# A change to a kernel

A Trainium2 kernel in raw Bass. Each change is traced through the code before it is run; then its result is given, and at the end why.

## The inputs

From the reference program:

~~~python
kernel_name = 'mk_conv_preact_d4_conv_nchw128_r2_f963cf'
~~~

The reference program's inputs, by name, type and shape:

~~~text
x: float32 [16, 64, 64, 64]
L0_conv_experts: float32 [4, 64, 64, 3, 3]
L0_conv_bias: float32 [4, 64]
L0_conv_w1: float32 [32, 64]
L0_conv_b1: float32 [32]
L0_conv_w2: float32 [4, 32]
L0_conv_b2: float32 [4]
L1_conv_w_d: float32 [64, 64, 9]
L1_conv_b_d: float32 [64]
L1_conv_w_u: float32 [64, 64, 9]
L1_conv_b_u: float32 [64]
L1_conv_w_r: float32 [64, 64, 9]
L1_conv_b_r: float32 [64]
L1_conv_w_l: float32 [64, 64, 9]
L1_conv_b_l: float32 [64]
L2_conv_qk_w: float32 [128, 64]
L2_conv_qk_b: float32 [128]
L2_conv_lepe_w: float32 [64, 1, 3, 3]
L2_conv_lepe_b: float32 [64]
L3_conv_w_d: float32 [64, 64, 9]
L3_conv_b_d: float32 [64]
L3_conv_w_u: float32 [64, 64, 9]
L3_conv_b_u: float32 [64]
L3_conv_w_r: float32 [64, 64, 9]
L3_conv_b_r: float32 [64]
L3_conv_w_l: float32 [64, 64, 9]
L3_conv_b_l: float32 [64]
~~~

## The kernel

This version passes the check below. Parts that the changes do not touch are left out, as marked.

~~~python
from contextlib import ExitStack
import concourse.bass as bass
from concourse import mybir
P = 128
B, C, H, W = 16, 64, 64, 64
HALF = 64
J = 32
GROUPS = 32
KTAPS = 9
NBLK = 5
NB = B // 2
PADJ = 2
# ... lines 13 to 18 left out
AX_X = mybir.AxisListType.X
def semaphores(nc, ctx, tag):
    taken = []
    def sem(name):
        taken.append(nc.alloc_semaphore(name=f"{tag}_{name}"))
        return taken[-1]
# ... lines 25 to 29 left out
BLOCKS = J + 1
# ... lines 31 to 38 left out
class SweepWeights:
    def __init__(self, nc, ctx, tag):
        sb = lambda name, shape, dt=F32: ctx.enter_context(nc.sbuf_tensor(f"{tag}_{name}", shape, dt))
        self.raw = sb("w_raw", [P, 4, NBLK * P])
        self.bias = sb("bias", [P, 4])
        self.neg_bias = sb("neg_bias", [P, 4])
        sem = semaphores(nc, ctx, f"{tag}w")
        self.bias_in = sem("bias_in")
        self.loaded = [sem(f"loaded{k}") for k in range(4)]
def load_sweep_weights(sp, weights, w_blocks, biases):
    sp.dma_start(weights.raw[:, 0, :], w_blocks[:, 0, :]).then_inc(weights.loaded[0], 16)
    sp.dma_start(weights.bias[:, :], biases).then_inc(weights.bias_in, 16)
    for k in range(1, 4):
        sp.dma_start(weights.raw[:, k, :], w_blocks[:, k, :]).then_inc(weights.loaded[k], 16)
LOADS = 16
def sweeps(nc, ctx, S, weights, tag, fetch, final=None):
    def sb(name, shape, dt=F32):
        return ctx.enter_context(nc.sbuf_tensor(f"{tag}_{name}", shape, dt))
    sem = semaphores(nc, ctx, tag)
    w_raw, bias, neg_bias, loaded = weights.raw, weights.bias, weights.neg_bias, weights.loaded
# ... lines 59 to 63 left out
    conv = [ctx.enter_context(nc.psum_tensor(f"{tag}_conv{p}", [P, 512], F32)) for p in range(2)]
# ... lines 65 to 84 left out
    def quarter(hj, pw, ph):
        src = S[pw * HALF:(pw + 1) * HALF, bass.ds(hj * 2 + ph, 1), :, :].rearrange("p a j b -> p (a j) b")
        dst = S[ph * HALF:(ph + 1) * HALF, bass.ds(hj * 2 + 2, 2), :, :].rearrange("p q (j r) b -> p (q j) r b", r=2)[:, :, pw, :]
        return dst, src
    QUARTERS = [(0, 0), (1, 0), (0, 1), (1, 1)]
    with nc.Block() as block:
# ... lines 91 to 96 left out
        def _(act):
            def biased_row(k, i, p):
                act.wait_ge(hi_ready[p], turns_before(k, i) + 1)
                nc.scalar.activation(row_b[p][:, :, :], line(k, at_step(k, i), p), ACT.Identity,
                                     bias=bias[:, k:k + 1]).then_inc(row_b_ready[p], 1)
# ... lines 102 to 139 left out
        def _(pool):
            for k in range(1, 4):
                pool.wait_ge(w_hi_ready, k)
                nc.gpsimd.tensor_tensor(w_lo[:, k, :], w_raw[:, k, :], w_hi[:, k, :].bitcast(F32), ALU.subtract).then_inc(rest_ready, 1)
# ... lines 144 to 146 left out
        def _(dve):
            def split(p, row, turns):
                nc.vector.tensor_scalar(inner(x_hi[p]), row, 1.0, None, ALU.mult).then_inc(hi_ready[p], 1)
                dve.wait_ge(hi_ready[p], turns)
                nc.vector.tensor_tensor(inner(x_lo[p]), row, inner(x_hi[p]).bitcast(F32), ALU.subtract).then_inc(lo_ready[p], 1)
            def step(k, i, p):
                done = done_before(k, i)
                row = line(k, at_step(k, i), p)
                dve.wait_ge(row_b_ready[p], done + 1)
                dve.wait_ge(conv_done[p], done + 1)
                nc.vector.scalar_tensor_tensor(
                    out=row, in0=conv[p][:, 0:NB * J].rearrange("p (j b) -> p j b", b=NB),
                    scalar=neg_bias[:, k:k + 1], in1=row_b[p][:, :, :],
                    op0=ALU.max, op1=ALU.add).then_inc(new_ready[p], 1)
                dve.wait_ge(new_ready[p], done + 1)
                split(p, row, turns_before(k, i) + 2)
# ... lines 163 to 171 left out
            nc.vector.tensor_tensor(w_lo[:, 0, :], w_raw[:, 0, :], w_hi[:, 0, :].bitcast(F32), ALU.subtract).then_inc(w_ready, 1)
            dve.wait_ge(weights.bias_in, LOADS)
            nc.vector.tensor_scalar_mul(neg_bias[:, :], bias[:, :], -1.0).then_inc(b_ready, 1)
# ... lines 175 to 189 left out
        def _(pe):
            for k in range(4):
# ... lines 192 to 195 left out
                with pe.Fori(0, STEPS) as i:
                    turns = pe.snap(turns_before(k, i) + 1)
                    for p in range(2):
                        out = conv[p][:, 0:NB * J]
# ... lines 200 to 208 left out
                        mm.then_inc(conv_done[p], 1)
def wait_from(eng, sem, value):
    if not isinstance(value, int) or value > 0:
        eng.wait_ge(sem, value)
CH = 4
CB = J // CH
# ... lines 215 to 221 stand in the diff
class Chain:
    def __init__(self, eng, sem):
        self.eng, self.sem, self.count, self.offset = eng, sem, 0, 0
    def step(self, instruction):
        instruction.then_inc(self.sem, 1)
        self.count += 1
        self.eng.wait_ge(self.sem, self.offset + self.count)
    def carry(self, pause):
        self.eng.tensor_tensor(pause, pause, pause, ALU.mult).then_inc(self.sem, 1)
# ... lines 231 to 244 left out
def newton_rsqrt(eng, chain, out, guess, half_var, one_half, tmp, ready):
    for i in range(3):
        chain.step(eng.tensor_tensor(tmp, guess, guess, ALU.mult))
        chain.step(eng.tensor_tensor(tmp, tmp, half_var, ALU.mult))
        chain.step(eng.tensor_tensor(tmp, one_half, tmp, ALU.subtract))
        if i < 2:
            chain.step(eng.tensor_tensor(guess, guess, tmp, ALU.mult))
    eng.tensor_tensor(out, guess, tmp, ALU.mult).then_inc(ready, 1)
def rsqrt_guess(nc, chain, guess, half, var):
    chain.step(nc.vector.tensor_scalar(half.bitcast(I32), var.bitcast(I32), 1, None, ALU.logical_shift_right))
    chain.step(nc.vector.tensor_scalar(var, var, 0.5, None, ALU.mult))
    return nc.vector.tensor_scalar(guess.bitcast(I32), half.bitcast(I32), -1.0, float(0x5f3759df), ALU.mult, ALU.add)
TAPS = 3
WT = 2 * TAPS * P
SPLIT = 17
PARTS = ((0, SPLIT), (SPLIT, J))
def dyn_conv(nc, ctx, S, x_in, x1_out, experts, bias_k, w1, b1, w2, b2, group_avg, identity):
    def sb(name, shape, dt=F32):
        return ctx.enter_context(nc.sbuf_tensor(f"dc_{name}", shape, dt))
    sem = semaphores(nc, ctx, "dc")
    lo, hi = slice(0, HALF), slice(HALF, P)
    raw = [sb(f"raw{u}", [P, J, W]) for u in range(PER)]
    xz_hi = [sb(f"xz_hi{u}", [P, J + 1, WP], F32R) for u in range(2)]
    xz_lo = [sb(f"xz_lo{u}", [P, J + 1, WP], F32R) for u in range(2)]
    halves = lambda t: t.rearrange("p (b f) -> p b f", b=2)
    ex_rest = sb("ex", [P, KE - 1, WT])
    ex = [halves(S[:, 2 * J:2 * BLOCKS, :, :].rearrange("p q j b -> p (q j b)")[:, 0:WT])] + [halves(ex_rest[:, i, :]) for i in range(KE - 1)]
# ... lines 272 to 274 left out
    avg = sb("avg", [P, P])
    ones = sb("ones", [HID, P])
    w1s = sb("w1s", [P, HID])
    bn = sb("bn", [P, 2, CH, 6])
    small = sb("small", [P, 80])
    pause = small[:, 70:71]
    b1s, h, w2s, w2h = small[0:HID, 0:1], small[0:HID, 1:2], small[0:HID, 4:8], small[0:HID, 8:12]
    b2s, bks = small[:, 12:16], small[:, 16:20]
    logit, prob, alpha, bprod = small[:, 20:24], small[:, 24:28], small[:, 28:32], small[:, 32:36]
    top, total, beff, gmean = small[:, 36:37], small[:, 37:38], small[:, 38:39], small[:, 39:40]
    stat = [small[:, 40 + 4 * i:44 + 4 * i].rearrange("p (a b) -> p a b", a=2) for i in range(3)]
    mv, me, gs = stat
    sq = small[:, 52:54]
    var = small[:, 54:56]
    guess, sq_pool, three_halves = small[:, 64:66], small[:, 66:68], small[:, 68:70]
    res_affine = [small[:, 56 + 2 * u:58 + 2 * u] for u in range(2)]
    inp_affine = small[:, 60:62]
    minus_mean, weight = [small[:, 62 + u:63 + u] for u in range(2)], small[:, 72:76]
    with_input = [(lo, 0, P, lo), (hi, 1, P + HALF, hi)]
    conv = [ctx.enter_context(nc.psum_tensor(f"dc_conv{u}", [P, 512], F32)) for u in range(CH)]
    mixed = ctx.enter_context(nc.psum_tensor("dc_mixed", [P, 2, 512], F32))
    w_mix = mixed[:, :, 0:TAPS * P]
    group_ps, gate_ps = (ctx.enter_context(nc.psum_tensor(f"dc_{x}", [P, 512], F32)) for x in ("group", "gate"))
    group_ps = group_ps[:, 0:4].rearrange("p (a b) -> p a b", a=2)
    hid_ps, logit_ps = gate_ps[0:HID, 8:9], gate_ps[:, 0:KE]
    consts_in, ex_in, set_up = sem("consts_in"), sem("ex_in"), sem("set_up")
    raw_in = [sem(f"raw_in{u}") for u in range(PER)]
    x1_stored, s_done = sem("x1_stored"), sem("s_done")
# ... lines 303 to 308 stand in the diff
    hid_done, h_ready, w2h_ready = sem("hid_done"), sem("h_ready"), sem("w2h_ready")
    logit_done, logit_ready, prob_ready = sem("logit_done"), sem("logit_ready"), sem("prob_ready")
    dve_step, pool_step = sem("dve_step"), sem("pool_step")
    RES, INP = 0, 1
    def chunk(t, q):
        return t[:, q * CB:(q + 1) * CB, :].rearrange("p i w -> p (i w)")
# ... lines 315 to 319 left out
    def slot_move(n, u, parity, ph, pw):
        part = slice(ph * HALF, (ph + 1) * HALF)
        dst = S[pw * HALF:(pw + 1) * HALF, ph:2 * J:2, :, bass.ds(n, 1)].rearrange("p h w a -> p h (w a)")
        src = raw[u][part, :, :].rearrange("p i (w q) -> p q i w", q=2)[:, pw]
        return dst, src, res_affine[parity][part, 0:1], res_affine[parity][part, 1:2]
    def exists(n):
        return not isinstance(n, int) or n < B
    def walk(eng, sample, chain=None, per_turn=0, marks=None):
        sample(0, 0)
        sample(0, 1)
        with eng.Fori(0, TURNS) as t:
            if chain:
                chain.turn(t, per_turn)
            for k in range(2, 2 + PER):
# ... lines 334 to 340 left out
    with nc.Block() as block:
        @block.sync
        def _(sp):
            def load(n, u):
                for half in range(2):
                    sp.dma_start(raw[u][half * HALF:(half + 1) * HALF, :, :],
                                 x_in[bass.ds(n, 1), :, :, half, :].rearrange("a c i w -> (a c) i w")
                                 ).then_inc(raw_in[u], 16)
            def store(n, u):
# ... lines 350 to 356 stand in the diff
                    n = t * PER + u
                    store(n, u)
                    sp.wait_ge(x1_stored, n * 16 + 16)
                    sp.wait_ge(s_done, n * 4 + 4)
                    load(n + PER, u)
            for n in range(B - PER, B):
                store(n, n % PER)
            sp.wait_ge(x1_stored, 16 * B)
        @block.gpsimd
        def _(pool):
# ... lines 367 to 371 left out
            def sample(t, k):
                n = t * PER + k
                if exists(n + 1 if isinstance(n, int) else n):
                    rstd(n + 1, INP, inp_affine[:, 0:1])
                if not (isinstance(n, int) and n == 0):
# ... lines 377 to 380 left out
            rstd(0, INP, inp_affine[:, 0:1])
            walk(pool, sample, chain, PER * 2 * NEWTON_STEPS)
            rstd(B - 1, RES, res_affine[(B - 1) % 2][:, 0:1])
        @block.scalar
        def _(act):
            act.dma_start(avg[:, :], group_avg).then_inc(consts_in, 16)
            for half in range(2):
                act.dma_start(w1s[half * HALF:(half + 1) * HALF, :], w1).then_inc(consts_in, 16)
                act.dma_start(bks[half * HALF:(half + 1) * HALF, :], bias_k).then_inc(consts_in, 16)
            act.dma_start(b1s, b1.rearrange("(c a) -> c a", a=1)).then_inc(consts_in, 16)
# ... lines 391 to 398 stand in the diff
                if not isinstance(m, int) or m >= 2:
                    act.wait_ge(conv_done, m * CH - CH)
                for part in (lo, hi):
                    nc.scalar.activation(slots_of(xz_hi[k % 2], part, z), rows_of(raw[k % PER], part, z), ACT.Identity,
                                         bias=minus_mean[k % 2][part, :]).then_inc(hi_ready, 1)
            def evacuate(g, u_raw, q, n):
                act.wait_ge(conv_done, g + 1)
                act.wait_ge(beff_ready, n + 1)
                nc.scalar.activation(chunk(raw[u_raw], q), conv[q][:, :], ACT.Identity, bias=beff).then_inc(evac_done, 1)
            def hidden(m):
                act.wait_ge(hid_done, m + 1)
                nc.scalar.activation(h, hid_ps, ACT.Relu, bias=b1s, scale=0.5).then_inc(h_ready, 1)
# ... lines 411 to 454 stand in the diff
                pe.wait_ge(me_ready[c], n + 1)
                nc.tensor.matmul(group_ps[:, c, :], avg[:, :], me[:, c, :], start=True, stop=True).then_inc(group_done[c], 1)
            def hid(m):
                pe.wait_ge(gmean_ready, m + 1)
                nc.tensor.matmul(hid_ps, w1s[:, :], gmean, start=True, stop=True).then_inc(hid_done, 1)
            def logits(m):
                pe.wait_ge(w2h_ready, m + 1)
                nc.tensor.matmul(logit_ps, ones[:, :], w2h, start=True, stop=True).then_inc(logit_done, 1)
            def products(q, w, x, blk, first=False, last=False):
                for dw in range(TAPS):
                    at = (blk * TAPS + dw) * P
                    for j, part in enumerate(w):
                        mm = nc.tensor.matmul(conv[q][:, :], part[:, at:at + P], x[:, q * CB + blk:q * CB + blk + CB, dw:dw + W],
                                              start=(first and dw == j == 0), stop=(last and dw == TAPS - 1))
                return mm
            def products_high(n, q, u, blk):
                if blk == 0:
                    if q == 0:
                        pe.wait_ge(w_ready, n + 1)
                    if q % 2 == 0:
                        pe.wait_ge(hi_ready, n * 4 + (q + 2))
                    wait_from(pe, evac_done, n * CH + (q + 1 - CH))
                products(q, (w_hi[u], w_lo[u]), xz_hi[u], blk, first=(blk == 0))
            def products_low(n, q, u):
                if q % 2 == 0:
                    pe.wait_ge(lo_ready, n * 4 + (q + 2))
                products(q, (w_hi[u],), xz_lo[u], 0)
                products(q, (w_hi[u],), xz_lo[u], 1, last=True).then_inc(conv_done, 1)
# ... lines 483 to 506 stand in the diff
            hid(0)
            logits(0)
            walk(pe, sample)
            group(B - 1, RES)
        @block.vector
        def _(dve):
            chain = Chain(dve, dve_step)
            marks = {}
            def input_stats(t, k, q):
                if q == 0:
                    dve.wait_ge(raw_in[k % PER], t * 32 + 32 * (k // PER + 1))
                marks["input"] = chain.mark(nc.vector.bn_stats(bn[:, 1, q, :], chunk(raw[k % PER], q)))
# ... lines 519 to 522 left out
            def squares(c):
                one = slice(c, c + 1)
                chain.step(nc.vector.tensor_tensor(sq[:, one], mv[:, c, 0:1], mv[:, c, 0:1], ALU.mult))
                nc.vector.tensor_copy(me[:, c, 0:1], mv[:, c, 0:1])
                nc.vector.tensor_tensor(me[:, c, 1:2], sq[:, one], mv[:, c, 1:2], ALU.add).then_inc(me_ready[c], 1)
            def group_var(n, c, u):
# ... lines 529 to 531 left out
                if c == INP:
                    nc.vector.tensor_scalar(minus_mean[u % 2], gs[:, INP, 0:1], -1.0, None, ALU.mult).then_inc(mean_ready, 1)
                chain.step(nc.vector.tensor_tensor(sq[:, one], gs[:, c, 0:1], gs[:, c, 0:1], ALU.mult))
                chain.step(nc.vector.scalar_tensor_tensor(out=var[:, one], in0=gs[:, c, 1:2], scalar=GN_EPS, in1=sq[:, one],
                                                          op0=ALU.add, op1=ALU.subtract))
                rsqrt_guess(nc, chain, guess[:, one], sq[:, one], var[:, one]).then_inc(var_ready[c], 1)
            def result_affine(n, u):
                dve.wait_ge(rstd_ready[RES], n + 1)
                nc.vector.scalar_tensor_tensor(out=res_affine[u % 2][:, 1:2], in0=gs[:, RES, 0:1], scalar=-1.0,
                                               in1=res_affine[u % 2][:, 0:1], op0=ALU.mult,
                                               op1=ALU.mult).then_inc(affine_ready, 1)
            def gate_mean(m, u):
                dve.wait_ge(rstd_ready[INP], m + 1)
                nc.vector.tensor_scalar(gmean, mv[:, INP, 0:1], minus_mean[u % 2], inp_affine[:, 0:1],
                                        ALU.add, ALU.mult).then_inc(gmean_ready, 1)
            def gate_hidden(m):
                dve.wait_ge(h_ready, m + 1)
                nc.vector.tensor_scalar(w2h, w2s, h, None, ALU.mult).then_inc(w2h_ready, 1)
            def softmax_in(m):
                dve.wait_ge(logit_done, m + 1)
                chain.step(nc.vector.tensor_tensor(logit, logit_ps, b2s, ALU.add))
                chain.step(nc.vector.reduce_max(top, logit, AX_X))
                nc.vector.tensor_scalar(logit, logit, top, None, ALU.subtract).then_inc(logit_ready, 1)
            def mixing_weights(m):
# ... lines 556 to 568 stand in the diff
                        nc.vector.tensor_tensor(cell, cell, eye[part, cols], ALU.add).then_inc(w_mixed, 1)
            def low_weights(m, u):
                dve.wait_ge(w_hi_ready, m + 1)
                nc.vector.tensor_tensor(halves(w_lo[u][:, :]), w_mix, halves(w_hi[u][:, :]).bitcast(F32), ALU.subtract).then_inc(w_ready, 1)
            def remainder(m, k, z):
                dve.wait_ge(hi_ready, m * 4 + (2 * z + 2))
                for part in (lo, hi):
                    nc.vector.scalar_tensor_tensor(out=slots_of(xz_lo[k % 2], part, z), in0=rows_of(raw[k % PER], part, z),
                                                   scalar=minus_mean[k % 2][part, :], in1=slots_of(xz_hi[k % 2], part, z).bitcast(F32),
                                                   op0=ALU.add, op1=ALU.subtract).then_inc(lo_ready, 1)
            def result_stats(g, u_raw, q):
                dve.wait_ge(evac_done, g + 1)
                marks["result"] = chain.mark(nc.vector.bn_stats(bn[:, 0, q, :], chunk(raw[u_raw], q)))
            def effective_bias(u):
                chain.step(nc.vector.tensor_tensor(bprod, bks, alpha, ALU.mult))
                chain.step(nc.vector.reduce_sum(beff, bprod, AX_X))
                nc.vector.tensor_tensor(beff, beff, minus_mean[u % 2], ALU.subtract).then_inc(beff_ready, 1)
            def sample(t, k):
                n = t * PER + k
                first, last = isinstance(n, int) and n == 0, isinstance(n, int) and n == B - 1
# ... lines 589 to 603 stand in the diff
                if not last:
                    softmax_in(n + 1)
# ... lines 606 to 618 stand in the diff
                        input_stats(t, k + 2, q)
                    aggregate("input", INP)
                    squares(INP)
                result_stats(n * CH + 2, k % PER, 2)
            for t in xz_hi:
                nc.vector.memset(t[:, :, :].bitcast(F32), 0.0).then_inc(set_up, 1)
            nc.vector.memset(ones[:, :], 1.0).then_inc(set_up, 1)
            nc.vector.memset(three_halves, 1.5).then_inc(set_up, 1)
            nc.vector.memset(pause, 1.0).then_inc(set_up, 1)
            dve.wait_ge(set_up, 7)
            for q in range(CH):
                input_stats(0, 0, q)
            aggregate("input", INP)
            squares(INP)
            dve.wait_ge(consts_in, 9 * 16)
# ... lines 634 to 651 stand in the diff
            squares(RES)
# ... lines 653 to 660 stand in the diff
        self.source0, self.source1 = band0, band1
        self.band0 = ctx.enter_context(nc.sbuf_tensor("lp_band0", [P, W, P], F32))
        self.band1 = ctx.enter_context(nc.sbuf_tensor("lp_band1", [P, W, HALF], F32))
        self.loaded = semaphores(nc, ctx, "lpb")("loaded")
    def early_sync(self, sp):
        for g in range(4):
# ... lines 667 to 674 left out
def local_part(nc, ctx, S, bands, affine, x1, x2, group_avg, lepe_b):
    def sb(name, shape, dt=F32):
        return ctx.enter_context(nc.sbuf_tensor(f"lp_{name}", shape, dt))
    sem = semaphores(nc, ctx, "lp")
# ... lines 679 to 697 left out
    with nc.Block() as block:
        @block.sync
        def _(sp):
            def load(n):
                sp.dma_start(xr[n % RING][:, :, :].rearrange("p i w -> p (i w)"), x1[n]).then_inc(x1_in[n % RING], 16)
            for n in range(RING):
                load(n)
            for n in range(B):
# ... lines 706 to 709 left out
                if n >= 2 and n - 2 + RING < B:
                    sp.wait_ge(x2_stored[(n - 2) % RING], 32 * ((n - 2) // RING + 1))
                    sp.wait_ge(normed, n - 1)
                    load(n - 2 + RING)
# ... lines 714 to 724 left out
        def _(act):
            def normalise(n):
                act.wait_ge(affine_ready, n + 1)
                nc.scalar.activation(columns_of(S, n), xr[n % RING][:, :, :], ACT.Identity,
                                     bias=affine[:, n, 1:2], scale=affine[:, n, 0:1]).then_inc(normed, 1)
            def keep(p, w):
                g = p * W + w
                act.wait_ge(taps_done, g + 1)
                nc.scalar.activation(column(every, slice(0, J), w, p), taps[g % 4][:, 0:J * NB].rearrange("p (i b) -> p i b", b=NB),
                                     ACT.Identity, bias=lb[:, w:w + 1]).then_inc(taps_kept, 1)
# ... lines 735 to 747 left out
        def _(pe):
            def group(n):
                pe.wait_ge(me_ready, n + 1)
                nc.tensor.matmul(group_ps[:, 2 * n:2 * n + 2], avg[:, :], me[:, n, :], start=True, stop=True).then_inc(group_done, 1)
# ... lines 752 to 761 left out
            for n in range(NB + 1):
                group(n)
            pe.wait_ge(bands.loaded, 8 * 16)
            pe.wait_ge(normed, NB)
            for w in range(W):
                if w and w % GROUP_EVERY == 0 and w // GROUP_EVERY < NB:
                    group(NB + w // GROUP_EVERY)
# ... lines 769 to 773 left out
        def _(dve):
            chain = Chain(dve, dve_step)
            def front(n):
                x, u = xr[n % RING], n % 2
                dve.wait_ge(x1_in[n % RING], 16 * (n // RING + 1))
                nc.vector.tensor_tensor(x[:, :, :], x[:, :, :], columns_of(S, n), ALU.add).then_inc(x2_ready, 1)
# ... lines 780 to 783 left out
            def middle(n, mark):
# ... lines 785 to 787 left out
                chain.step(nc.vector.tensor_tensor(sq[:, n:n + 1], mv[:, n, 0:1], mv[:, n, 0:1], ALU.mult))
                nc.vector.tensor_copy(me[:, n, 0:1], mv[:, n, 0:1])
                nc.vector.tensor_tensor(me[:, n, 1:2], sq[:, n:n + 1], mv[:, n, 1:2], ALU.add).then_inc(me_ready, 1)
            def variance(n):
# ... lines 792 to 794 left out
                chain.step(nc.vector.tensor_tensor(sq[:, c], gs[:, n, 0:1], gs[:, n, 0:1], ALU.mult))
                chain.step(nc.vector.scalar_tensor_tensor(out=var[:, c], in0=gs[:, n, 1:2], scalar=GN_EPS, in1=sq[:, c],
                                                          op0=ALU.add, op1=ALU.subtract))
                rsqrt_guess(nc, chain, guess[:, c], sq[:, c], var[:, c]).then_inc(var_ready, 1)
            def shift(n):
                dve.wait_ge(rstd_ready, n + 1)
                nc.vector.scalar_tensor_tensor(out=affine[:, n, 1:2], in0=gs[:, n, 0:1], scalar=-1.0, in1=affine[:, n, 0:1],
                                               op0=ALU.mult, op1=ALU.mult).then_inc(affine_ready, 1)
# ... lines 803 to 805 left out
            for n in range(B + 2):
                if n < B:
                    mark = front(n)
                if n >= 2:
                    shift(n - 2)
# ... lines 811 to 816 left out
def attention(nc, ctx, S, affine, x2, x3, consts, rotations, wq_in, wk_in, bq_in, bk_in):
    def sb(name, shape, dt=F32):
        return ctx.enter_context(nc.sbuf_tensor(f"at_{name}", shape, dt))
    sem = semaphores(nc, ctx, "at")
# ... lines 821 to 841 left out
    small = sb("small", [P, 64])
    ks, minus, pause, three_halves = small[:, 0:1], small[:, 1:2], small[:, 2:3], small[:, 3:4]
    ksh = small[:, 20:36].rearrange("p (b i) -> p b i", b=4)
    mv, me, gs = small[:, 8:10], small[:, 10:12], small[:, 12:14]
    sq, var, guess, sq_pool = (small[:, 14 + i:15 + i] for i in range(4))
    out_affine = small[:, 18:20]
# ... lines 848 to 869 left out
    def walk(eng, body, chain=None, per_turn=0):
# ... lines 871 to 892 left out
    def is_first(m):
        return isinstance(m, int) and m == 0
    def before_last(m, ahead):
        return not isinstance(m, int) or m + ahead < B
    def slot_move(m, u, g, pw):
        dst = S[parts[pw], 0:2 * J, g * 16:(g + 1) * 16, bass.ds(m, 1)].rearrange("p h w a -> p h (w a)")
        src = res[u][parts[g], :, :].rearrange("p c (w q) -> p q c w", q=2)[:, pw]
        return dst, src, out_affine[parts[g], 0:1], out_affine[parts[g], 1:2]
    with nc.Block() as block:
        @block.sync
        def _(sp):
            def load_res(m, u):
                if not isinstance(m, int) or m >= 2:
# ... lines 906 to 910 left out
            def store_x3(m, u):
                sp.wait_ge(x3_ready, m * 4 + 4)
                for g in range(2):
                    for q in range(2):
                        dst = x3[bass.ds(m, 1), parts[q], :].rearrange("a p (i w) -> (a p) i w", i=J)[:, :, g * J:(g + 1) * J]
                        src = res[u][parts[g], :, :].rearrange("p (i q) w -> p q i w", q=2)[:, q]
                        sp.dma_start(dst, src).then_inc(x3_stored, 16)
# ... lines 918 to 944 left out
        def _(act):
            def normalise(m, u, z):
# ... lines 947 to 949 left out
                nc.scalar.activation(cells, cells, ACT.Identity, bias=affine[:, bass.ds(m, 1), 1:2].rearrange("p a b -> p (a b)"),
                                     scale=affine[:, bass.ds(m, 1), 0:1].rearrange("p a b -> p (a b)")).then_inc(g_ready, 1)
# ... lines 952 to 955 left out
            def k_exp(m, b):
                act.wait_ge(k_done, m * 4 + (b + 1))
                wait_from(act, kvh_done, m * 8 + (2 * b - 2))
                nc.scalar.activation(k[b % 2][:, :, :], tk_ps[b % 2][:, :].rearrange("p (i w) -> p i w", i=ROWS),
                                     ACT.Exp, bias=minus).then_inc(ke_ready, 1)
# ... lines 961 to 966 left out
            def keep_kvd(m, g):
                act.wait_ge(kvd_done, m * 2 + (g + 1))
                wait_from(act, out_done, m * 4)
                for a in range(2):
                    nc.scalar.activation(kvd[:, 8 * g:8 * g + 8, a, 0:W], out_ps[a].rearrange("p (i w) -> p i w", i=8),
                                         ACT.Identity, scale=sign).then_inc(kvd_ready, 1)
            def q_exp(m, c):
                act.wait_ge(q_done, m * 4 + (c + 1))
                wait_from(act, out_done, m * 4 + (c - 1))
                nc.scalar.activation(q[c % 2][:, :, :], q_ps[:, :].rearrange("p (i t) -> p i t", i=4), ACT.Exp, bias=minus).then_inc(qe_ready, 1)
            def to_slot(m, u, pw):
                act.wait_ge(affine_ready, m + 1)
                dst, src, scale, shift = slot_move(m, u, 1, pw)
                nc.scalar.activation(dst, src, ACT.Identity, bias=shift, scale=scale).then_inc(slot_act, 1)
            def body(m, u):
# ... lines 982 to 1012 left out
                if prev:
                    to_slot(m - 1, 1 - u, 0)
# ... lines 1015 to 1018 left out
                if prev:
                    to_slot(m - 1, 1 - u, 1)
# ... lines 1021 to 1039 left out
            for pw in range(2):
                to_slot(B - 1, 1, pw)
        @block.tensor
        def _(pe):
# ... lines 1044 to 1128 left out
            def group(m):
                pe.wait_ge(me_ready, m + 1)
                nc.tensor.matmul(group_ps, avg, me, start=True, stop=True).then_inc(group_done, 1)
            def body(m, u):
# ... lines 1133 to 1152 left out
                for b in range(2):
# ... lines 1154 to 1156 left out
                    if b == 0 and prev:
                        pe.wait_ge(km_ready, m + 1)
                        group(m - 1)
# ... lines 1160 to 1196 left out
            group(B - 1)
        @block.vector
        def _(dve):
# ... lines 1200 to 1206 left out
            def ks_sum(m, b):
                dve.wait_ge(kvh_ready, m * 8 + (2 * b + 2))
                nc.vector.tensor_tensor(ksh[:, b, :], kvh[b % 2][:, :, 0], kvh[b % 2][:, :, 2 * W + 1], ALU.add).then_inc(ks_read, 1)
            def keep_kvp(m):
# ... lines 1211 to 1213 left out
                nc.vector.reduce_sum(kvp[:, W:W + 1], ksh.rearrange("p b i -> p (b i)"), AX_X).then_inc(kvp_ready, 1)
            def weights(m):
# ... lines 1216 to 1218 left out
                nc.vector.tensor_tensor(dkv[:, :], kv_ps[:, 0:W], mask, ALU.mult).then_inc(dkv_ready, 1)
                chain.step(nc.vector.tensor_copy(ks, kv_ps[:, W:W + 1]))
                nc.vector.tensor_scalar(kvd[:, :, :, W:W + HEADS].rearrange("p i a h -> p (i a) h"),
                                        mask8.unsqueeze(1).to_broadcast([P, J, HEADS]), ks, None, ALU.mult).then_inc(km_ready, 1)
# ... lines 1223 to 1227 left out
            def result(m, u, c):
                dve.wait_ge(out_done, m * 4 + (c + 1))
                cells = both[:, :].rearrange("p (r f) -> p r f", r=2)[:, :, 0:4 * (W + HEADS)].rearrange("p r (i f) -> p r i f", i=4)
                chain.step(nc.vector.tensor_scalar(rz[:, :, :, :], cells[:, :, :, W:W + HEADS], 1e-6, None, ALU.add))
                chain.step(nc.vector.reciprocal(rz[:, :, :, :], rz[:, :, :, :]))
                wait_from(dve, y_turned, m * 4 + (c - 1))
                for r in range(2):
                    nc.vector.tensor_tensor(y[c % 2][:, :, r, :].rearrange("p i (h e) -> p i h e", e=HD),
                                            cells[:, r, :, 0:W].rearrange("p i (h e) -> p i h e", e=HD),
                                            rz[:, r, :, :].unsqueeze(3).to_broadcast([P, 4, HEADS, HD]), ALU.mult).then_inc(out_read, 1)
                dve.wait_ge(out_read, m * 8 + (2 * c + 2))
                local = columns_of(S, m).rearrange("p (r i) w -> p i r w", r=2)[:, 4 * c:4 * c + 4]
                nc.vector.tensor_tensor(y[c % 2][:, :, :, :], y[c % 2][:, :, :, :], local, ALU.add).then_inc(y_ready, 1)
            def finish(m, u, c):
# ... lines 1242 to 1245 left out
                nc.vector.tensor_tensor(columns, columns, turned_ps[:, :].rearrange("p (i c) -> p c i", i=8), ALU.add).then_inc(x3_ready, 1)
# ... lines 1247 to 1250 left out
            def stats():
# ... lines 1252 to 1254 left out
                chain.step(nc.vector.tensor_tensor(sq, mv[:, 0:1], mv[:, 0:1], ALU.mult))
                nc.vector.tensor_copy(me[:, 0:1], mv[:, 0:1])
                nc.vector.tensor_tensor(me[:, 1:2], sq, mv[:, 1:2], ALU.add).then_inc(me_ready, 1)
            def variance(m):
                dve.wait_ge(group_done, m + 1)
                chain.step(nc.vector.tensor_copy(gs, group_ps))
                chain.step(nc.vector.tensor_tensor(sq, gs[:, 0:1], gs[:, 0:1], ALU.mult))
                chain.step(nc.vector.scalar_tensor_tensor(out=var, in0=gs[:, 1:2], scalar=GN_EPS, in1=sq, op0=ALU.add, op1=ALU.subtract))
                rsqrt_guess(nc, chain, guess, sq, var).then_inc(var_ready, 1)
            def shift(m):
                dve.wait_ge(rstd_ready, m + 1)
                nc.vector.scalar_tensor_tensor(out=out_affine[:, 1:2], in0=gs[:, 0:1], scalar=-1.0, in1=out_affine[:, 0:1],
                                               op0=ALU.mult, op1=ALU.mult).then_inc(affine_ready, 1)
                dve.wait_ge(affine_ready, m + 1)
            def to_slot(m, u):
                for pw in range(2):
                    dst, src, scale, shift_ = slot_move(m, u, 0, pw)
                    nc.vector.tensor_scalar(dst, src, scale, shift_, ALU.mult, ALU.add).then_inc(slot_dve, 1)
            def body(m, u):
# ... lines 1274 to 1303 left out
                if prev:
                    shift(m - 1)
# ... lines 1306 to 1309 left out
                if prev:
                    to_slot(m - 1, 1 - u)
# ... lines 1312 to 1321 left out
            chain.step(nc.vector.tensor_scalar(b_raw[:, :, :], b_raw[:, :, :], 1.0, None, ALU.add))
            chain.step(nc.vector.tensor_copy(b_hi[:, :, :], b_raw[:, :, :]))
            chain.step(nc.vector.tensor_tensor(b_raw[:, :, :], b_raw[:, :, :], b_hi[:, :, :].bitcast(F32), ALU.subtract))
            chain.step(nc.vector.tensor_copy(b_lo[:, :, :], b_raw[:, :, :]))
            chain.step(nc.vector.tensor_tensor(b_low[:, :, :], b_raw[:, :, :], b_lo[:, :, :].bitcast(F32), ALU.subtract))
            chain.step(nc.vector.tensor_scalar(b_raw[:, :, :], b_hi[:, :, :].bitcast(F32), sel[0], None, ALU.mult))
            for part, pick in ((b_lo, sel[1]), (b_low, sel[2])):
                chain.step(nc.vector.scalar_tensor_tensor(out=b_raw[:, :, :], in0=part[:, :, :].bitcast(F32), scalar=pick,
                                                          in1=b_raw[:, :, :], op0=ALU.mult, op1=ALU.add))
# ... lines 1331 to 1378 left out
    for ph in range(2):
# ... lines 1380 to 1392 left out
class FinalSum:
    def __init__(self, nc, ctx, S, x3, out):
        self.nc, self.S, self.x3, self.out = nc, S, x3, out
        self.buf = [ctx.enter_context(nc.sbuf_tensor(f"fs_buf{u}", [P, J, PART], F32)) for u in range(BUFS)]
        sem = semaphores(nc, ctx, "fs")
# ... lines 1398 to 1403 left out
    def load(self, sp, item):
        if item >= BUFS:
            sp.wait_ge(self.stored[item % BUFS], 32 * (item // BUFS))
        src = self.x3[item % B].rearrange("p (i w) -> p i w", w=W)[:, :, self.columns(item)]
        sp.dma_start(self.buf[item % BUFS][:, :, :], src).then_inc(self.loaded[item % BUFS], 16)
# ... lines 1409 to 1413 left out
    def add(self, eng, item):
# ... lines 1415 to 1426 left out
    def early_pool(self, pool, new_ready, count):
        for p in range(2):
            pool.wait_ge(new_ready[p], count)
        for item in range(B):
            pool.wait_ge(self.loaded[item % BUFS], 16 * (item // BUFS + 1))
            self.add(self.nc.gpsimd, item).then_inc(self.early_summed, 1)
POOL_ITEMS = [item for item in range(B, ITEMS) if item % 3 == 2]
DVE_ITEMS = [item for item in range(B, ITEMS) if item % 3 != 2]
def final_sum(nc, final):
# ... lines 1436 to 1440 left out
    with nc.Block() as block:
# ... lines 1442 to 1453 left out
        def _(dve):
            for item in DVE_ITEMS:
                dve.wait_ge(final.loaded[item % BUFS], 16 * (item // BUFS + 1))
                final.add(nc.vector, item).then_inc(final.late_summed["dve"], 1)
        @block.gpsimd
        def _(pool):
            for item in POOL_ITEMS:
                pool.wait_ge(final.loaded[item % BUFS], 16 * (item // BUFS + 1))
                final.add(nc.gpsimd, item).then_inc(final.late_summed["pool"], 1)
def build(nc, a, out):
    x1 = nc.dram_tensor("x1_scratch", [B, P, J * W], F32, kind="Internal").ap()
    x2 = nc.dram_tensor("x2_scratch", [B, C, H, W], F32, kind="Internal").ap()
    x3 = nc.dram_tensor("x3_scratch", [B, P, J * W], F32, kind="Internal").ap()
    with ExitStack() as whole:
        S = whole.enter_context(nc.sbuf_tensor("S", [P, 2 * BLOCKS, J, B], F32))
# ... lines 1469 to 1477 left out
        affine = whole.enter_context(nc.sbuf_tensor("affine", [P, B, 2], F32))
# ... lines 1479 to 1530 left out
~~~

## The check

Each version is built for the chip and then run in the instruction-level simulator with its race detector on. The run must end, and the outputs must be finite and agree with the reference within bounds. A version can fail by a data race, a semaphore race, a deadlock, NaN or inf, wrong values, a read of memory that it has not written, or a refusal by the build. The simulator fills memory that was never written with NaN and refuses most reads of bytes that still belong to an earlier tile. The race detector takes semaphore waits and drains, with what follows from them, as order. Queue order serves between TensorE's matmuls and transposes, except in the row-tile case below; on another engine it does not order a compute instruction's write after an earlier compute instruction's read, whatever the distance. It also counts as data races, when nothing orders them, two engines on one PSUM bank and 32-partition quadrant, reads included; two matmuls from different row tiles of one tiling mode into one bank and quadrant; and two Pool instructions in which different Q7 cores both read or both write the same 16 partitions, the cores being counted from each operand's start partition. A wait on an engine's compute instruction covers its earlier compute instructions. Most reads of SBUF or PSUM bytes last written under another tensor's name are refused, padding included.

## Change 1, to the kernel above

~~~diff
--- before.py
+++ after.py
@@ -215,7 +215,7 @@
 WP = W + 2
 KE = 4
 HID = 32
-PER_LOOP = 34
+PER_LOOP = 32
 PER = 4
 TURNS = 3
 GN_EPS = 1e-5
@@ -303,6 +303,7 @@
     hi_ready, lo_ready, mean_ready = sem("hi_ready"), sem("lo_ready"), sem("mean_ready")
     conv_done, evac_done, beff_ready = sem("conv_done"), sem("evac_done"), sem("beff_ready")
     w_mixed, w_hi_ready, w_ready = sem("w_mixed"), sem("w_hi_ready"), sem("w_ready")
+    weight_ready, first_mixed = sem("weight_ready"), sem("first_mixed")
     me_ready, group_done, var_ready, rstd_ready = ([sem(f"{kind}_{x}") for kind in ("res", "inp")]
                                                    for x in ("me_ready", "group_done", "var_ready", "rstd_ready"))
     affine_ready, gmean_ready = sem("affine_ready"), sem("gmean_ready")
@@ -350,7 +351,10 @@
                 sp.wait_ge(evac_done, n * CH + CH)
                 sp.dma_start(x1_out[bass.ds(n, 1), :, :].rearrange("a p f -> (a p) f"),
                              raw[u][:, :, :].rearrange("p i w -> p (i w)")).then_inc(x1_stored, 16)
-            for n in range(PER):
+            load(0, 0)
+            sp.dma_start(ex[0], halves(experts[:, 0, :])).then_inc(ex_in, 16)
+            sp.dma_start(ex_rest[:, :, :], experts[:, 1:KE, :]).then_inc(ex_in, 16)
+            for n in range(1, PER):
                 load(n, n)
             with sp.Fori(0, B // PER - 1) as t:
                 for u in range(PER):
@@ -391,8 +395,6 @@
             act.dma_start(w2s, w2).then_inc(consts_in, 16)
             act.dma_start(b2s, b2.rearrange("(a k) -> a k", a=1).to_broadcast([P, KE])).then_inc(consts_in, 16)
             act.dma_start(eye[:, :], identity).then_inc(consts_in, 16)
-            act.dma_start(ex[0], halves(experts[:, 0, :])).then_inc(ex_in, 16)
-            act.dma_start(ex_rest[:, :, :], experts[:, 1:KE, :]).then_inc(ex_in, 16)
             def centre(t, k, z):
                 m = t * PER + k
                 act.wait_ge(mean_ready, m + 1)
@@ -411,44 +413,55 @@
             def exps(m):
                 act.wait_ge(logit_ready, m + 1)
                 nc.scalar.activation(prob, logit, ACT.Exp, accum_out=total).then_inc(prob_ready, 1)
+            def first_expert(m):
+                act.wait_ge(weight_ready, m + 1)
+                nc.scalar.activation(w_mix, ex[0], ACT.Identity, scale=weight[:, 0:1]).then_inc(first_mixed, 1)
             def high_weights(m, u):
                 act.wait_ge(w_mixed, m * 2 + 2)
                 nc.scalar.copy(halves(w_hi[u][:, :]), w_mix).then_inc(w_hi_ready, 1)
-            def to_slot(n, u, ph):
+            def to_slot(n, u, ph, pw):
                 act.wait_ge(affine_ready, n + 1)
-                for pw in range(2):
-                    dst, src, scale, shift = slot_move(n, u, u % 2, ph, pw)
-                    nc.scalar.activation(dst, src, ACT.Identity, bias=shift, scale=scale).then_inc(s_done, 1)
+                dst, src, scale, shift = slot_move(n, u, u % 2, ph, pw)
+                nc.scalar.activation(dst, src, ACT.Identity, bias=shift, scale=scale).then_inc(s_done, 1)
             def sample(t, k):
                 n = t * PER + k
                 first, last = isinstance(n, int) and n == 0, isinstance(n, int) and n == B - 1
+                second = isinstance(n, int) and n == 1
                 if not first:
                     evacuate(n * CH - 1, (k - 1) % PER, CH - 1, n - 1)
+                if not first and not second:
+                    to_slot(n - 2, (k - 2) % PER, 1, 1)
                 if not last:
                     centre(t, k + 1, 0)
                 evacuate(n * CH, k % PER, 0, n)
                 if not last:
                     hidden(n + 1)
+                    centre(t, k + 1, 1)
                     exps(n + 1)
-                    centre(t, k + 1, 1)
+                    first_expert(n + 1)
                 evacuate(n * CH + 1, k % PER, 1, n)
+                if not first:
+                    to_slot(n - 1, (k - 1) % PER, 0, 0)
                 if not last:
                     high_weights(n + 1, (k + 1) % 2)
                 if not first:
-                    to_slot(n - 1, (k - 1) % PER, 0)
+                    to_slot(n - 1, (k - 1) % PER, 0, 1)
                 evacuate(n * CH + 2, k % PER, 2, n)
                 if not first:
-                    to_slot(n - 1, (k - 1) % PER, 1)
+                    to_slot(n - 1, (k - 1) % PER, 1, 0)
             act.wait_ge(set_up, 7)
             act.wait_ge(consts_in, 9 * 16)
             centre(0, 0, 0)
-            centre(0, 0, 1)
             hidden(0)
             exps(0)
+            act.wait_ge(ex_in, 2 * 16)
+            first_expert(0)
+            centre(0, 0, 1)
             high_weights(0, 0)
             walk(act, sample)
             evacuate(B * CH - 1, B % PER - 1, CH - 1, B - 1)
-            to_slot(B - 1, (B - 1) % PER, 0)
+            to_slot(B - 2, (B - 2) % PER, 1, 1)
+            to_slot(B - 1, (B - 1) % PER, 0, 0)
         @block.tensor
         def _(pe):
             def group(n, c):
@@ -483,24 +496,26 @@
             def sample(t, k):
                 n, u = t * PER + k, k % 2
                 first, last = isinstance(n, int) and n == 0, isinstance(n, int) and n == B - 1
-                if not last:
-                    group(n + 1, INP)
                 products_high(n, 0, u, 0)
                 products_high(n, 0, u, 1)
                 products_low(n, 0, u)
                 if not last:
-                    hid(n + 1)
+                    group(n + 1, INP)
                 products_high(n, 1, u, 0)
                 if not first:
                     group(n - 1, RES)
+                products_high(n, 1, u, 1)
+                if not last:
+                    hid(n + 1)
+                products_low(n, 1, u)
+                products_high(n, 2, u, 0)
                 if not last:
                     logits(n + 1)
-                products_high(n, 1, u, 1)
-                products_low(n, 1, u)
-                for q in range(2, CH):
-                    products_high(n, q, u, 0)
-                    products_high(n, q, u, 1)
-                    products_low(n, q, u)
+                products_high(n, 2, u, 1)
+                products_low(n, 2, u)
+                products_high(n, 3, u, 0)
+                products_high(n, 3, u, 1)
+                products_low(n, 3, u)
             pe.wait_ge(consts_in, 9 * 16)
             pe.wait_ge(set_up, 7)
             group(0, INP)
@@ -556,13 +571,12 @@
                 dve.wait_ge(prob_ready, m + 1)
                 chain.step(nc.vector.reciprocal(total, total))
                 nc.vector.tensor_scalar(alpha, prob, total, None, ALU.mult)
-                chain.step(nc.vector.tensor_scalar(weight, prob, total, inp_affine[:, 0:1], ALU.mult, ALU.mult))
+                nc.vector.tensor_scalar(weight, prob, total, inp_affine[:, 0:1], ALU.mult, ALU.mult).then_inc(weight_ready, 1)
             def mix(m, u, e):
-                if e == 0:
-                    chain.step(nc.vector.tensor_scalar(w_mix, ex[0], weight[:, 0:1], None, ALU.mult))
-                else:
-                    chain.step(nc.vector.scalar_tensor_tensor(out=w_mix, in0=ex[e], scalar=weight[:, e:e + 1],
-                                                              in1=w_mix, op0=ALU.mult, op1=ALU.add))
+                if e == 1:
+                    dve.wait_ge(first_mixed, m + 1)
+                chain.step(nc.vector.scalar_tensor_tensor(out=w_mix, in0=ex[e], scalar=weight[:, e:e + 1],
+                                                          in1=w_mix, op0=ALU.mult, op1=ALU.add))
                 if e == KE - 1:
                     for part, blk, at, cols in with_input:
                         cell = w_mix[part, blk, at:at + HALF]
@@ -589,15 +603,14 @@
                 ahead = exists(n + 2 if isinstance(n, int) else n)
                 if not last:
                     group_var(n + 1, INP, k + 1)
+                effective_bias(k)
+                remainder(n, k, 1)
                 if not first:
                     result_stats(n * CH - 1, (k - 1) % PER, CH - 1)
-                effective_bias(k)
-                if not first:
                     aggregate("result", RES)
                     squares(RES)
                 if not last:
                     gate_mean(n + 1, k + 1)
-                    remainder(n + 1, k + 1, 0)
                     gate_hidden(n + 1)
                 if not first:
                     group_var(n - 1, RES, k - 1)
@@ -606,13 +619,14 @@
                 result_stats(n * CH, k % PER, 0)
                 if not last:
                     mixing_weights(n + 1)
-                    for e in range(KE):
-                        mix(n + 1, (k + 1) % 2, e)
+                    remainder(n + 1, k + 1, 0)
                 if not first:
                     result_affine(n - 1, k - 1)
+                if not last:
+                    for e in range(1, KE):
+                        mix(n + 1, (k + 1) % 2, e)
                 result_stats(n * CH + 1, k % PER, 1)
                 if not last:
-                    remainder(n + 1, k + 1, 1)
                     low_weights(n + 1, (k + 1) % 2)
                 if ahead:
                     for q in range(CH):
@@ -634,18 +648,17 @@
             group_var(0, INP, 0)
             gate_mean(0, 0)
             gate_hidden(0)
+            softmax_in(0)
+            mixing_weights(0)
+            dve.wait_ge(ex_in, 2 * 16)
+            for e in range(1, KE):
+                mix(0, 0, e)
+            low_weights(0, 0)
             remainder(0, 0, 0)
-            softmax_in(0)
-            remainder(0, 0, 1)
             for q in range(CH):
                 input_stats(0, 1, q)
             aggregate("input", INP)
             squares(INP)
-            mixing_weights(0)
-            dve.wait_ge(ex_in, 2 * 16)
-            for e in range(KE):
-                mix(0, 0, e)
-            low_weights(0, 0)
             walk(dve, sample, chain, PER * PER_LOOP, marks)
             result_stats(B * CH - 1, B % PER - 1, CH - 1)
             aggregate("result", RES)
@@ -653,8 +666,8 @@
             group_var(B - 1, RES, B - 1)
             result_affine(B - 1, B - 1)
             dve.wait_ge(affine_ready, B)
-            for pw in range(2):
-                dst, src, scale, shift = slot_move(B - 1, (B - 1) % PER, (B - 1) % 2, 1, pw)
+            for ph, pw in ((0, 1), (1, 0), (1, 1)):
+                dst, src, scale, shift = slot_move(B - 1, (B - 1) % PER, (B - 1) % 2, ph, pw)
                 nc.vector.tensor_scalar(dst, src, scale, shift, ALU.mult, ALU.add)
 class Bands:
     def __init__(self, nc, ctx, band0, band1):
~~~

### Trace

1. The diff, in order.
 - `PER_LOOP` goes 34 to 32, the DVE chain steps per sample.
 - New semaphores `weight_ready` and `first_mixed`.
 - Both expert DMAs (`ex_in`) move from ACT to SP, behind `load(0, 0)`.
 - ACT: `first_expert` writes `w_mix` (the two PSUM banks of `mixed`); `to_slot` takes one `pw` and is spread out, with (1,1) delayed by one sample; `exps` goes after `centre(.., 1)`; the prologue is reordered.
 - PE: `group(n+1, INP)` goes after the q=0 products; `group(n-1, RES)`, `hid` and `logits` are placed among q=1 and q=2.
 - DVE: `weight` increments `weight_ready`; `mix` starts at e=1; `effective_bias` and `remainder(n, k, 1)` go ahead of `result_stats(n*CH-1)`; the prologue is reordered.
 - Tail: ACT moves two quarters of the slots, DVE three.

2. Chain count. The old loop chained the `weight` instruction and `mix` with e=0; neither is chained now, and no new chain step is added per sample. 34 - 2 = 32, which agrees with the constant.

3. Expert loads. Two DMAs of 16 on `ex_in` now start on SP. ACT does `act.wait_ge(ex_in, 2 * 16)` before `first_expert(0)`, and DVE waits for 32 before `mix(0, 0, 1)`. `ex[0]` lives in S rows 64 and 65, 768 of 1024 floats; slot writes go to `ph:2 * J:2`, rows 0 to 63. Nothing overlaps, and the bytes are written under the name S.

4. `w_mix` on ACT. Could `first_expert(m)` write while DVE still reads for m-1, or while the earlier `high_weights(m-1)` read is unordered? ACT waits `weight_ready >= m+1`. That increment comes from DVE after `low_weights(m-1)`, which waited `w_hi_ready >= m`, so both reads are covered. DVE `mix` e=1 waits `first_mixed >= m+1`, so the banks are not shared in time. ScalarE writes fp32 to PSUM, which the Trainium skill's PSUM page allows.

5. `weight` and `alpha` without a chain step. DVE reads `weight` in `mix` after `first_mixed`, and ACT raised that only after `weight_ready`, so the read is ordered. `alpha` is issued before `weight` and is covered by the same increment. `weight` of m+1 is rewritten after `first_mixed >= m+1` was met, so ACT's read is over. `total` and `prob` are rewritten by `exps` after `logit_ready`, later than DVE's reads.

6. Slots. s_done gets one increment from `to_slot(n-2, .., 1, 1)` and three for n-1, so four per sample, all from ACT in order; SP's `n * 4 + 4` stays right. `res_affine[n % 2]` is rewritten for sample n once `var_ready[RES]` follows `result_stats(4n+3)`, which waits `evac_done` 4n+4; ACT's evacuation 4n+3 is behind `to_slot(n-2, .., 1, 1)`. Ordered. The raw buffer of n-2 is released in ACT sample n, early enough for `input_stats` of n+2 at the end of DVE sample n.

7. PE order, deadlock. In sample n the q=0 products need `w_ready` n+1, `hi_ready` 4n+2, `lo_ready` 4n+2 and `evac_done` 4n-3, all from sample n-1 or the prologue. `group(n+1, INP)` needs `squares(INP)`, also earlier. `hid(n+1)` needs `gate_mean`, behind `squares(RES)`, which needs evacuation 4n-1 only. `logits` follows `gate_hidden`. No cycle appears.

8. `group_ps` bank. Does PE's RES matmul collide with DVE's copy of the INP result? It waits `me_ready[RES]`, raised after `group_var(n+1, INP)` on DVE. The next INP matmul waits a `me_ready[INP]` raised after the RES read. Both close.

9. The moved `effective_bias`. It ends in `reduce_sum(beff, ...)` as a chain step and a subtract into `beff` that increments `beff_ready`. `beff` is a single column, `small[:, 38:39]`. ACT reads it in `evacuate(g, ...)` as `bias=beff`. At the start of ACT sample n stands `evacuate(n * CH - 1, ..., n - 1)`, which must read the bias of sample n-1. What holds DVE's write for n until that read is over?
 - Before the change, `result_stats(n * CH - 1, ...)` came first, with `dve.wait_ge(evac_done, g + 1)`, that is 4n.
 - Now the DVE order is `group_var(n + 1, INP)`, `effective_bias(k)`, `remainder(n, k, 1)`, then `result_stats`.

10. Numbers for n=1. ACT: `evacuate(3, 0, 3, 0)` waits `conv_done >= 4` and `beff_ready >= 1`, then reads `beff`. DVE: `group_var(2, INP)` waits on PE's `group(2, INP)` (its first lines, 529-531, are left out; its sibling `variance` waits `group_done`). PE issued that after the q=0 products of sample 1, whose waits are `w_ready` 2, `hi_ready` 6, `evac_done` 1 and `lo_ready` 6. `hi_ready` 6 comes from `centre(.., 1, 0)` in ACT sample 0; `w_ready` 2 goes back to `high_weights(1)` in ACT sample 0. The last evacuation before DVE's write that any wait covers is g=2: DVE's own `result_stats(2)` in sample 0 waited `evac_done >= 3`. Evacuation g=3 needs `evac_done` 4, which nothing on the path waits for.

11. Could another path cover it? `beff_ready >= 1` orders ACT after the old write, not before the new one. `conv_done` 4 precedes both sides and orders neither against the other. `me_ready[INP]` for sample 2 was raised in DVE sample 0, after `result_stats(2)`. Nothing in ACT sample 1 reaches DVE before its write. The same holds for a middle trip, n=6: read in g=23, write for sample 6, with `evac_done` 24 only waited for afterwards. The last, n=15, repeats it with g=59.

12. Weighing. The unordered pair is ACT's read of `beff` for q=3 of sample n-1 against DVE's write for sample n. It lacks an ordering wait on every schedule from n=1 on, so the race detector should report it whether or not the value actually goes wrong; the q=0 products in between probably leave the timing mostly harmless. Nothing earlier was found in the prologue, the bank use or the counts. The forecast is a data race on `beff`.

Verdict before the run: it fails with a data race (chance of passing: 5 in 100).

### Result

The version failed with a data race.

~~~text
RaceCondition: Single-core race (core 0)
WRITE(dc_small) without proper synchronization with prior op READ(dc_small) which is Activation instruction #29, but this WRITE is only synchronized with Activation instructions through #28.
Prior Instruction I-839 : ACT Activation wait:S[dc_beff_ready]>=1 out=[dt.float32@dc_raw0_set+1536:[[2048, 128], [1, 512]]] in=[dt.float32@dc_conv3_set:[[512, 128], [1, 512]], dt.float32@dc_small_set+38:[[80, 128], [1, 1]], 1, 0] func=ActivationFunctionType.Identity  update:S[dc_evac_done]++1
Current Instruction I-2184 : DVE TensorReduce wait:S[dc_dve_step]>=54 out=[dt.float32@dc_small_set+38:[[80, 128], [1, 1]]] in=[dt.float32@dc_small_set+32:[[80, 128], [1, 4]]] op=AluOpType.add axis=AxisListType.X  update:S[dc_dve_step]++1
~~~

## Trying a fix

Steps 9 and 10 found it: I-839 is `evacuate(3, 0, 3, 0)`, reading `dc_conv3` and `dc_small` column 38; I-2184 is the `reduce_sum` of `effective_bias(1)`. A repair can put `evac_done` 4n before that write; `result_stats(n * CH - 1, ...)` already waits for it.

~~~diff
--- before.py
+++ after.py
@@ -604,8 +604,9 @@
                 if not last:
                     group_var(n + 1, INP, k + 1)
-                effective_bias(k)
                 remainder(n, k, 1)
                 if not first:
                     result_stats(n * CH - 1, (k - 1) % PER, CH - 1)
+                effective_bias(k)
+                if not first:
                     aggregate("result", RES)
                     squares(RES)
~~~

DVE now waits `evac_done` 4n before it rewrites `beff`. That evacuation needs only products of sample n-1 and the old bias, while the new bias is first needed at evacuation g=4n, so no cycle arises. `remainder(n, k, 1)` keeps its early place, and the chain steps per sample remain 32. The remaining risk is a race that the first report hid, in the reordered prologue, the slot moves or the left-out lines. Chance of passing: 88 in 100.

The patched version passed the check.

The run confirms that `evac_done` 4n ahead of the `beff` write closes the race, and no second fault showed; the patched version was not run on a chip. The patch cures the fault and gives up only the early place of `effective_bias(k)`. The forecast's "needs only products of sample n-1 and the old bias" is false: evacuation 4n-1 also queues behind ACT's slot moves, with their `affine_ready` waits. No cycle follows.

## Why change 1 failed

The deciding rule comes from the stated check: a write after another engine's read must be ordered behind that read by semaphore waits or drains, directly or through what follows from them. Before the change, `result_stats(n * CH - 1, ...)` stood ahead of `effective_bias(k)` and supplied it; `beff_ready` orders only the read after the old write.

A run on a chip could go wrong: the Trainium skill's architecture overview calls unsynced concurrent access to the same memory a real hazard, and evacuation could use a partial or later bias.

The trace in hindsight. The forecast was right, and steps 9 and 10 decided it.

Step 12's "the q=0 products in between probably leave the timing mostly harmless" was a guess that no run tested, and its ground is missing at n=15: `if not last` skips `group_var` there, so `effective_bias` follows `result_stats(58)` with no wait on those products.

Step 7's "needs evacuation 4n-1 only" is false: ahead of `squares(RES)` DVE also runs `remainder(n, k, 1)`, which waits for `hi_ready` 4n+4, and `group_var`. No cycle follows. Step 11's "after `result_stats(2)`" is false: in DVE sample 0 `squares(INP)` stands before `result_stats(n * CH + 2, k % PER, 2)`; the missing wait is unaffected. Step 6's "four per sample" is false for samples 0 and 1, with 0 and 3; SP's threshold still holds.

Steps 8 and 10 lean on left-out lines of `group_var`. The patched version, which passed, settles the doubts about slots, `w_mix` and deadlock for the simulator.

To carry over. When a step that overwrites a single-buffered value is moved ahead of another step in a software pipeline, check whether that other step's wait was what covered the other engine's last read of the old value.
